# A change to a kernel

A Trainium2 kernel in raw Bass. Each change is traced through the code before it is run; then its result is given, and at the end why.

## The inputs

From the reference program:

~~~python
kernel_name = 'mk_prb_d2_jaxref_r4_36f51a'
~~~

The reference program's inputs, by name, type and shape:

~~~text
L0_attn_x: float32 [1, 2048, 512]
L0_attn_wq: float32 [512, 512]
L0_attn_wk: float32 [512, 128]
L0_attn_wv: float32 [512, 128]
L0_attn_wo: float32 [512, 512]
L0_ffn_W_up: float32 [2048, 512]
L0_ffn_W_gate: float32 [2048, 512]
L0_ffn_W_down: float32 [512, 2048]
L1_attn_Wq: float32 [512, 512]
L1_attn_bq: float32 [512]
L1_attn_Wk: float32 [512, 512]
L1_attn_bk: float32 [512]
L1_attn_Wv: float32 [512, 512]
L1_attn_bv: float32 [512]
L1_attn_Wg: float32 [512, 512]
L1_attn_bg: float32 [512]
L1_ffn_Wa: float32 [512, 1536]
L1_ffn_Wp: float32 [512, 512]
L1_ffn_w_std: float32 [16]
L1_ffn_w_rec: float32 [16]
~~~

## The kernel

This version passes the check below. Parts that the changes do not touch are left out, as marked.

~~~python
from contextlib import ExitStack
import numpy as np
import concourse.bass as bass
from concourse import mybir
F32 = mybir.dt.float32
F32R = mybir.dt.float32r
ALU = mybir.AluOpType
ACT = mybir.ActivationFunctionType
AX = mybir.AxisListType
P = 128
TOK = 2048
DIM = 512
KT = DIM // P
EXPERT = 2048
QT = TOK // P
CH = 512
NCH = TOK // CH
TPC = CH // P
NEG = -3.0e38
# ... lines 20 to 23 left out
ATTN0 = dict(HG=4, KH=1, VH=1, DH=16, VW=32, SCALE=16 ** -0.5, GROUPS=8, HALVES=2)
ATTN1 = dict(HG=2, KH=2, VH=2, DH=32, VW=32, SCALE=32 ** -0.5, GROUPS=8)
QK0 = 768
def chunk(c):
    return slice(c * CH, (c + 1) * CH)
def layernorm_steps(c, X, xh, xl, xc, sq, std, rstd, mean, var, ones_mean, eps, S, split=False):
# ... lines 30 to 47 left out
        for part in parts:
# ... lines 49 to 54 left out
        for i, part in enumerate(parts):
# ... lines 56 to 73 left out
        for part in parts:
# ... lines 75 to 78 left out
        for i, part in enumerate(parts):
# ... lines 80 to 82 left out
        for i, part in enumerate(parts):
# ... lines 84 to 86 left out
    return dict(mean=pe_mean, centre=dve_centre, square=act_square, var=pe_var, root=act_root,
                scale=dve_scale, high=act_high, low=dve_low, low_done=count(c + 1))
def product(pe, out, wh, wl, xh, xl):
    for k in range(KT):
        pe.matmul(out, wh(k), xh(k), start=k == 0, stop=False)
        pe.matmul(out, wh(k), xl(k), start=False, stop=False)
        mm = pe.matmul(out, wl(k), xh(k), start=False, stop=k == KT - 1)
    return mm
LN_SEMS = ("mean", "centred", "squared", "var", "root", "inverse", "scaled", "high", "low")
def project0(nc, keep, ln_sem, A, X, xh, xl, ones_mean, eps, masks, first, D):
    with ExitStack() as ctx:
        def sb(n, shape, dt=F32):
            return ctx.enter_context(nc.sbuf_tensor(f"p0_{n}", shape, dt))
        def psum(n, shape):
            return ctx.enter_context(nc.psum_tensor(f"p0_{n}", shape, F32))
        def sem(n):
            return keep.enter_context(nc.semaphore(f"p0_{n}"))
        COLS = QK0 + P
        PIECE = 1024
# ... lines 106 to 112 stand in the diff
        rope = [sb(f"rope{i}", [P, 2, CH]) for i in range(2)]
        sign = sb("sign", [P, 1])
        prod = sb("prod", [P, 4, CH])
        rot = [sb(f"rot{i}", [P, CH]) for i in range(2)]
        free = prod[:, 0:2, :].rearrange("p s n -> p (s n)")
        raw_mask = [free[:, 0:P], free[:, P:2 * P], free[:, 2 * P:4 * P].rearrange("p (s n) -> p s n", s=2),
# ... lines 119 to 125 stand in the diff
        root_one = sb("root_one", [P, 1])
        mean, var = psum("mean", [P, CH]), psum("var", [P, CH])
        pair = [psum(f"pair{i}", [P, 2, CH]) for i in range(2)]
        ps_v = psum("ps_v", [P, TPC, P])
# ... lines 130 to 138 left out
        high_done = sem("high_done")
        low_done = sem("low_done")
# ... lines 141 to 152 left out
        count = [0] * NO
# ... lines 154 to 392 left out
LEAD = 25
# ... lines 394 to 397 left out
def output_steps(X, o_d, z_d, w_d, y_d, HT, T, S):
# ... lines 399 to 451 left out
    def unit(pe, u, maps):
# ... lines 453 to 456 left out
        oh, ol = T["oh"][b], T["ol"][b]
        for m in maps:
# ... lines 459 to 463 left out
            pe.matmul(T["bank"][m], T["wl"][:, k, cols], oh, start=False, stop=k == KT - 1).then_inc(S["y_done"], 1)
    def add(dve, c):
        for m in range(KT):
            dve.wait_ge(S["y_done"], KT * (KT * c + KT - 1) + m + 1)
            dve.tensor_tensor(X[:, m, chunk(c)], X[:, m, chunk(c)], T["bank"][m], ALU.add).then_inc(S["added"], 1)
    def store_out(sp, c):
        if y_d is not None:
            sp.wait_ge(S["added"], KT * (c + 1))
            sp.dma_start(y_d.rearrange("(k p) n -> p k n", p=P)[:, :, chunk(c)], X[:, :, chunk(c)]).then_inc(S["y_out"], 16)
            if c == NCH - 1:
# ... lines 474 to 479 stand in the diff
    return 0 if gathered(c, t) else max(0, t + 1 - TPC * c) * P
def attention(nc, shared, stale, name, cfg, D, n_layer, neg_ident, mask, X, w_d, y_d, first):
    HG, KH, VH, DH, VW, SCALE = (cfg[k] for k in ("HG", "KH", "VH", "DH", "VW", "SCALE"))
    GROUPS, HALVES = cfg["GROUPS"], cfg["HALVES"]
    q_d, k_d, v_d, o_d, s_d, z_d, m_d = (D[f"{x}{n_layer}"] for x in "qkvoszm")
    PAIRS = HG // 2
    KC = 3 * DH
    KM = KC + 2
    ROWS = P // HALVES
    ONES0 = KC // 32 * 32
    CT = P // HG
    VD = CT // 2
    STORES = 2 * 16 * HG
    NS = 3
    NE = 6
    NZ = 4
    Z_LOAD, Z_DELAY = 6, 10
    ROWS_F = HG * TPC
# ... lines 498 to 500 left out
    BLOCKS = [(g, c, i, kc, p) for g in range(GROUPS) for c in range(NCH) for i, kc in CHUNK_BLOCKS[c] for p in range(PAIRS)]
    GROUP_BLOCKS = len(BLOCKS) // GROUPS
    LAST_BLOCK = {(g, c): n for n, (g, c, i, kc, p) in enumerate(BLOCKS)}
    FLIP_DELAY = 2 * PAIRS
    FLIP_AT = {n + 1 + FLIP_DELAY: f for f, n in enumerate(sorted(LAST_BLOCK.values()))}
# ... lines 506 to 515 stand in the diff
    def entry(n):
        return n + flips_before(n)
    def flip_entry(n):
        return min(n, len(BLOCKS)) + flips_before(n) - 1
    with ExitStack() as ctx:
        def sb(n, shape, dt=F32):
            return ctx.enter_context(nc.sbuf_tensor(f"{name}_{n}", shape, dt))
        def psum(n, shape):
            return ctx.enter_context(nc.psum_tensor(f"{name}_{n}", shape, F32))
        def sem(n):
# ... lines 526 to 537 stand in the diff
        ps_1 = [psum(f"ps_1{i}", [P, 2, CH]) for i in range(2)]
        ps_s = [psum(f"ps_s{i}", [P, CH]) for i in range(3)]
        ps_o = psum("ps_o", [P, CH])
        blank, part_init = sem("blank"), sem("part_init")
        landed, v_landed = [sem(f"landed{i}") for i in range(NS)], [sem(f"v_landed{i}") for i in range(NS)]
        scores1, taken1 = sem("scores1"), sem("taken1")
        part_max, row_high = sem("part_max"), sem("row_high")
        rows_out = [sem(f"rows_out{i}") for i in range(2)]
        rows_in = [sem(f"rows_in{i}") for i in range(2)]
# ... lines 547 to 564 left out
        PIECES = 6 * HALVES + 1
# ... lines 566 to 569 left out
        def _(sp):
            for n in LN_SEMS:
                sp.sem_clear(stale[n])
            def load(g, pieces):
                s = g % NS
                k_heads = k_d[:, g * KH:(g + 1) * KH].rearrange("s h r n -> s r h n")
                q_heads = q_d[:, g * HG:(g + 1) * HG].rearrange("s (p e) r n -> e s r p n", e=HALVES)
                moves = []
                for e in range(HALVES):
                    r0 = e * ROWS
                    for n, (k_part, q_part) in enumerate(((0, 0), (1, 0), (0, 1))):
                        part = slice(r0 + n * DH, r0 + (n + 1) * DH)
                        moves.append((k_st[s][part].bitcast(F32), k_heads[k_part]))
                        moves.append((q_st[s][part].bitcast(F32), q_heads[e, q_part]))
                for n in pieces:
                    if n < PIECES - 1:
                        sp.dma_start(*moves[n]).then_inc(landed[s], 16)
                    else:
                        sp.dma_start(v_st[s][:, :, :, :].rearrange("p h t w -> p (h t w)"), v_d[g]).then_inc(v_landed[s], 16)
# ... lines 589 to 600 left out
            def store(g, c):
                j = g * NCH + c
                sp.wait_ge(staged, j + 1)
                for h in range(HG):
                    r, n = h * CT, g * HG + h
                    sp.dma_start(s_d[n:n + 1, chunk(c)], o_sb[j % 2][r + VD:r + VD + 1, :]).then_inc(stored[j % 2], 16)
                    sp.dma_start(o_d[n * VD:(n + 1) * VD, chunk(c)], o_sb[j % 2][r:r + VD, :]).then_inc(stored[j % 2], 16)
# ... lines 608 to 614 left out
            def store_sums(g, c):
                j = g * NCH + c
# ... lines 617 to 629 stand in the diff
                if s - FINAL in range(0, 4 * KT, 4):
                    out["load_weights"](sp, (s - FINAL) // 4)
                if s + 5 in UNIT_AT:
                    load_unit(UNIT_AT[s + 5])
                if s >= len(STEP_LIST) - NU:
                    load_unit(s - len(STEP_LIST) + NU + 2 * KT)
# ... lines 636 to 665 left out
        def _(act):
# ... lines 667 to 688 left out
            stage(GROUPS - 1, NCH - 1, len(STEP_LIST) - 1)
            for u in range(2 * KT, 4 * KT):
                out["high"](act, u)
                if 2 * KT < u <= 3 * KT - 1:
                    act.wait_ge(z_out[(NCH - 1) % NZ], 16 * 2 * (u - 2 * KT))
# ... lines 694 to 700 stand in the diff
                if n % GROUP_BLOCKS == 0:
# ... lines 702 to 707 stand in the diff
                        h = 2 * p + e
                        r0, slot_h = h % HALVES * ROWS, h // HALVES
                        mm = pe.matmul(ps_1[m % 2][:, e, 0:w], q_st[s][r0:r0 + KC, slot_h, i * P:(i + 1) * P],
                                       k_st[s][r0:r0 + KC, h % KH, kc * CH:kc * CH + w], start=True, stop=True)
                else:
                    for j in range(TPC):
                        for e in (1, 0):
                            h = 2 * p + e
                            r0, slot_h = h % HALVES * ROWS, h // HALVES
                            tile = slice(c * CH + j * P, c * CH + (j + 1) * P)
                            pe.matmul(ps_1[m % 2][:, e, j * P:(j + 1) * P], q_st[s][r0:r0 + KC, slot_h, tile],
                                      k_st[s][r0:r0 + KC, h % KH, tile], start=j == 0, stop=False)
                    sel = mask["q"][0]
                    for part in range(HALVES):
                        for e in (1, 0):
                            r0 = (2 * p + e) % HALVES * ROWS
                            cols = ps_1[m % 2][:, e, :].rearrange("p (j s k) -> p s j k", j=TPC, s=HALVES)[:, part]
                            mm = pe.matmul(cols, sel[r0:r0 + ROWS, part, :], low_q[r0:r0 + ROWS, :, :],
                                           start=False, stop=part == HALVES - 1)
                mm.then_inc(scores1, 1)
            def flip(n):
                f, m = FLIP_AT[n], flip_entry(n)
                pe.wait_ge(part_max, f + 1)
                pe.wait_ge(taken1, m - 1)
                pe.matmul(ps_1[m % 2][0:ROWS_F, 0, 0:P], mx[f % 2][:, :, :].rearrange("p h i -> p (h i)"),
                          neg_ident[:, :], start=True, stop=True).then_inc(scores1, 1)
# ... lines 734 to 763 left out
            def times_v(s, c0, c1):
# ... lines 765 to 771 left out
                if (c, t) == (0, 0):
                    pe.wait_ge(v_landed[g % NS], 16 * (g // NS + 1))
# ... lines 774 to 776 left out
                first = t == 0 and (c0 == 0 or open_col(c, t) >= c0)
                for tile, cols in parts:
                    for h in range(HG):
                        mm = pe.matmul(ps_o[h * CT:h * CT + VW, cols], v_st[g % NS][:, h % VH, tile, :],
                                       ex[(s * PAIRS + h // 2) % NE][:, h % 2, cols],
# ... lines 782 to 797 stand in the diff
                    pe.wait_ge(rows_in[f % 2], ROWS_IN * (f // 2 + 1))
                for p in range(PAIRS):
                    n = SLOTS[s][p]
                    if gathered(c, t):
                        scores_gathered(s, p)
                    else:
                        scores(s, 2 * p)
# ... lines 805 to 811 stand in the diff
                            pe.wait_ge(taken1, flip_entry(LAST_ENTRY) + 1)
                        out["unit"](pe, UNIT_AT[s if first else s - 1], (0, 1) if first else (2, 3))
                    if not gathered(c, t):
                        scores(s, 2 * p + 1)
                    if 0 < s < TAIL:
                        times_v(s - 1, p * CH // PAIRS, (p + 1) * CH // PAIRS)
                if s >= TAIL:
                    times_v(s - 1, 0, CH)
            times_v(len(STEP_LIST) - 1, 0, CH)
            for u in range(2 * KT, 4 * KT):
# ... lines 822 to 829 stand in the diff
                dve.wait_ge(scores1, m + 1)
                bank = ps_1[m % 2]
                if i is not None:
                    w = min(CH, i * P - kc * CH)
                    dve.tensor_reduce(mx_part[:, 2 * p:2 * p + 2, i, kc], bank[:, :, 0:w], AX.X, ALU.max).then_inc(taken1, 1)
                else:
                    dve.tensor_reduce(mx_part[:, 2 * p:2 * p + 2, TPC * c:TPC * (c + 1), NCH],
                                      bank[:, :, :].rearrange("p e (j k) -> p e j k", j=TPC), AX.X, ALU.max).then_inc(taken1, 1)
# ... lines 838 to 842 left out
            def take_rows(n):
# ... lines 844 to 846 left out
                dve.wait_ge(scores1, m + 1)
                if f >= 2:
                    dve.wait_ge(rows_out[f % 2], 32 * (f // 2))
                dve.tensor_copy(high[:, :], bank).then_inc(row_high, 1)
                dve.wait_ge(row_high, f + 1)
                dve.tensor_tensor(low[:, :], bank, high[:, :].bitcast(F32), ALU.subtract).then_inc(taken1, 1)
            def invert(g, c):
                j = g * NCH + c
                dve.wait_ge(z_in[j % NZ], 16 * (j // NZ + 1))
# ... lines 856 to 862 stand in the diff
                    if n < len(BLOCKS):
                        maxima(n)
                        g, c, i, kc, p = BLOCKS[n]
# ... lines 866 to 891 left out
def attention_two(nc, shared, name, cfg, D, n_layer, neg_ident, mask, X, w_d, y_d, second):
    HG, DH, SCALE, GROUPS = (cfg[k] for k in ("HG", "DH", "SCALE", "GROUPS"))
    q_d, k_d, v_d, o_d, s_d, z_d, m_d = (D[f"{x}{n_layer}"] for x in "qkvoszm")
    LEAD1 = 24
    KC = 3 * DH
    KM = KC + 2
    OR = HG * DH
    NS = 3
# ... lines 900 to 902 left out
    ROWS_F = HG * TPC
# ... lines 904 to 906 left out
    FLIP_AT = {n + 3: f for f, n in enumerate(sorted(LAST_BLOCK.values()))}
    STEP_LIST = [(g, c, t) for g in range(GROUPS) for c, t in PASS2_STEPS]
# ... lines 909 to 926 left out
    with ExitStack() as ctx:
        def sb(n, shape, dt=F32):
            return ctx.enter_context(nc.sbuf_tensor(f"{name}_{n}", shape, dt))
        def psum(n, shape):
            return ctx.enter_context(nc.psum_tensor(f"{name}_{n}", shape, F32))
        def sem(n):
            return shared(f"at_{n}")
        q_st = [second["q"]] + [sb(f"q{i}", [P, HG, TOK], F32R) for i in range(1, NS)]
        k_st = [second["k"]] + [sb(f"k{i}", [P, HG, TOK], F32R) for i in range(1, NS)]
        v_st = [second["v"]] + [sb(f"v{i}", [P, HG, QT, DH]) for i in range(1, NS)]
# ... lines 937 to 941 left out
        mx_part = sb("mx_part", [P, HG, QT, NCH])
        mx = [sb(f"mx{i}", [P, HG, TPC]) for i in range(2)]
        rows = [[sb(f"rows{i}_{s}", [ROWS_F, P], F32R) for s in range(2)] for i in range(2)]
        z = [sb(f"z{i}", [P, ZN]) for i in range(NZ)]
        zr = [sb(f"zr{i}", [P, ZN]) for i in range(NZ)]
        ps_1 = [psum(f"ps_1{i}", [P, HG, CH]) for i in range(2)]
        ps_s = [psum(f"ps_s{i}", [P, CH]) for i in range(3)]
        ps_o = psum("ps_o", [P, CH])
        blank, part_init = sem("blank"), sem("part_init")
        landed, v_landed = [sem(f"landed{i}") for i in range(NS)], [sem(f"v_landed{i}") for i in range(NS)]
        scores1, taken1, sums_taken = sem("scores1"), sem("taken1"), sem("sums_taken")
        part_max, row_high = sem("part_max"), sem("row_high")
        rows_out = [sem(f"rows_out{i}") for i in range(2)]
        rows_in = [sem(f"rows_in{i}") for i in range(2)]
# ... lines 956 to 978 left out
        PIECES = 7
# ... lines 980 to 983 left out
            def load(g, pieces):
                s = g % NS
                k_heads = k_d[:, g * HG:(g + 1) * HG].rearrange("s h r n -> s r h n")
                q_heads = q_d[:, g * HG:(g + 1) * HG].rearrange("s h r n -> s r h n")
                moves = []
                for n, (k_part, q_part) in enumerate(((0, 0), (1, 0), (0, 1))):
                    part = slice(n * DH, (n + 1) * DH)
                    moves.append((k_st[s][part].bitcast(F32), k_heads[k_part]))
                    moves.append((q_st[s][part].bitcast(F32), q_heads[q_part]))
                for n in pieces:
                    if n < PIECES - 1:
                        sp.dma_start(*moves[n]).then_inc(landed[s], 16)
                    else:
                        sp.dma_start(v_st[s][:, :, :, :].rearrange("p h t w -> p (h t w)"), v_d[g]).then_inc(v_landed[s], 16)
# ... lines 998 to 1149 left out
            def max_scores(n):
                g, i, kc = BLOCKS[n]
                s = g % NS
                m = entry(n)
                w = min(CH, (i + 1) * P - kc * CH)
                if (i, kc) == (0, 0):
                    pe.wait_ge(landed[s], LOADS * (g // NS + 1))
                if m >= 2:
                    taken(m - 1)
                diagonal = kc == i // TPC
                for h in range(HG):
                    mm = pe.matmul(ps_1[m % 2][:, h, 0:w], q_st[s][0:KC, h, i * P:(i + 1) * P],
                                   k_st[s][0:KC, h, kc * CH:kc * CH + w], start=True, stop=not diagonal)
                    if diagonal:
                        mm = pe.matmul(ps_1[m % 2][:, h, w - P:w], sel[:, 0, :], low_q[:, :], start=False, stop=True)
                mm.then_inc(scores1, 1)
            def flip(n):
                f, m = FLIP_AT[n], flip_entry(n)
                pe.wait_ge(part_max, f + 1)
                taken(m - 1)
                pe.matmul(ps_1[m % 2][0:ROWS_F, 0, 0:P], mx[f % 2][:, :, :].rearrange("p h i -> p (h i)"),
                          neg_ident[:, :], start=True, stop=True).then_inc(scores1, 1)
# ... lines 1172 to 1225 left out
            def spin(count, out):
                for _ in range(count):
                    pe.matmul(out, sel[:, 0, :], k_st[0][:, 0, 0:CH], start=True, stop=True)
# ... lines 1229 to 1257 left out
        def _(dve):
# ... lines 1259 to 1330 left out
            dve.wait_ge(scores2, len(STEP_LIST) * HG + 1)
            out["invert_last"](dve, z_last, ps_s[0][OR:P, :])
            for u in range(2 * KT + 2, 3 * KT + 1):
                out["norm"](dve, u)
                out["low"](dve, u)
            out["add"](dve, 2)
            for u in range(3 * KT + 1, 4 * KT - 1):
                out["norm"](dve, u)
                out["low"](dve, u)
# ... lines 1340 to 1346 stand in the diff
        def psum(n, shape):
            return ctx.enter_context(nc.psum_tensor(f"mlp_{n}", shape, F32))
        def sem(n):
            return keep.enter_context(nc.semaphore(f"mlp_{n}"))
        QUARTERS, ET = 4, EXPERT // P // 4
        STEPS_Q = NCH * ET
        raw = [sb(f"raw{i}", [P, KT, CH]) for i in range(2)]
        w = [[sb(f"w{i}_{b}", [P, KT, CH], F32R) for i in range(3)] for b in range(2)]
        s = sb("s", [P, 3])
        half, nhalf = sb("half", [P, 3]), sb("nhalf", [P, 3])
        out_scale = sb("out_scale", [P, 1])
        act_up = [sb(f"act_up{i}", [P, CH]) for i in range(2)]
# ... lines 1359 to 1366 stand in the diff
        scale = sem("scale")
        shifted = sem("shifted")
        quantised = sem("quantised")
        up_done, gate_done = sem("up_done"), sem("gate_done")
        silu_done = sem("silu_done")
        hid_done = sem("hid_done")
        high_done = sem("high_done")
# ... lines 1374 to 1383 stand in the diff
        @block.sync
        def _(sp):
            views = [D["wup"].rearrange("(k p) e -> p k e", p=P), D["wgate"].rearrange("(k p) e -> p k e", p=P)]
            def load(n):
                q, i = n // 3 % QUARTERS, n % 3
                src = views[i][:, :, chunk(q)] if i < 2 else D["wdown"][chunk(q), :].rearrange("(e p) d -> p e d", p=P)
                if n >= 2:
                    sp.wait_ge(quantised, made(n - 2))
                sp.dma_start(raw[n % 2][:, :, :], src).then_inc(raw_in[n % 2], 16)
            for n in range(4):
                load(n)
# ... lines 1395 to 1403 stand in the diff
                last = pool.memset(rows.bitcast(F32), 1.0)
            last.then_inc(blank, 1)
            pool.wait_ge(blank, 1)
            for i, mask in enumerate(half_masks):
                if i > 0:
                    pool.wait_ge(part_init, i)
                pool.tensor_copy(first["low"][:, i], mask[:, :].unsqueeze(1).to_broadcast([P, TPC, P // 2])).then_inc(part_init, 1)
# ... lines 1411 to 1474 stand in the diff
            dve.wait_ge(scale, 1)
            dve.tensor_scalar(half[:, :], s[:, :], 0.5, None, ALU.mult).then_inc(scale, 1)
            dve.tensor_scalar(nhalf[:, :], s[:, :], -0.5, None, ALU.mult).then_inc(scale, 1)
            dve.tensor_tensor(out_scale[:, :], s[:, 1:2], s[:, 2:3], ALU.mult).then_inc(scale, 1)
            dve.wait_ge(scale, 4)
            def quantise(b, i, source, part, before):
                target, x = w[b][i][:, part[0], part[1]], source[:, part[0], part[1]]
                dve.tensor_scalar(target, x, half[:, i:i + 1], -1.0, ALU.is_gt, ALU.add).then_inc(shifted, 1)
                dve.wait_ge(shifted, before + 1)
# ... lines 1484 to 1490 stand in the diff
                last.then_inc(y_taken, 1)
            for i in range(3):
                dve.wait_ge(raw_in[i % 2], 16 * (i // 2 + 1))
                for e in range(ET):
# ... lines 1495 to 1521 stand in the diff
            return ctx.enter_context(nc.sbuf_tensor(f"gc_{n}", shape, dt))
        def psum(n, shape):
            return ctx.enter_context(nc.psum_tensor(f"gc_{n}", shape, F32))
        def sem(n):
            return keep.enter_context(nc.semaphore(f"gc_{n}"))
        MAPS = 4
        NB = 6
        xc, sq = sb("xc", [P, KT, CH]), sb("sq", [P, KT, CH])
        std, rstd = sb("std", [P, CH]), sb("rstd", [P, CH])
        HK = KT // 2
        PIECES = MAPS * 2
# ... lines 1533 to 1540 left out
        gate = sb("gate", [P, CH])
# ... lines 1542 to 1544 left out
        bank = [psum(f"bank{i}", [P, CH]) for i in range(NB)]
# ... lines 1546 to 1552 left out
        mapped = sem("mapped")
        key_done, gate_done = sem("key_done"), sem("gate_done")
# ... lines 1555 to 1684 left out
        def sb(n, shape, dt=F32):
            return ctx.enter_context(nc.sbuf_tensor(f"p1_{n}", shape, dt))
        def psum(n, shape):
            return ctx.enter_context(nc.psum_tensor(f"p1_{n}", shape, F32))
        def sem(n):
            return keep.enter_context(nc.semaphore(f"p1_{n}"))
        H, DH, TAIL = 16, 32, 8
        NO, NB = 4, 4
# ... lines 1693 to 1701 left out
        oh = [sb(f"oh{i}", [P, CH], F32R) for i in range(NO)]
        ol = [sb(f"ol{i}", [P, CH], F32R) for i in range(NO)]
        v_sb = [sb(f"v{i}", [P, H, DH]) for i in range(2)]
        bank = [psum(f"bank{i}", [P, CH]) for i in range(NB)]
        v_bank = [psum(f"v_bank{i}", [P, DIM]) for i in range(2)]
        w_in = [sem(f"w_in{i}") for i in range(2)]
        blank = reused["at_blank"]
        landed, v_landed = reused["at_landed0"], reused["at_v_landed0"]
# ... lines 1710 to 1715 left out
        mapped = sem("mapped")
        high_done, low_done = sem("high_done"), sem("low_done")
# ... lines 1718 to 1845 left out
def build(nc, D):
    def scratch(name, shape):
        D[name] = nc.dram_tensor(name, shape, F32, kind="Internal").ap()
    for n, cfg in enumerate((ATTN0, ATTN1)):
        G, HG = cfg["GROUPS"], cfg["HG"]
# ... lines 1851 to 1857 left out
    with ExitStack() as keep, ExitStack() as ctx:
        def sb(n, shape, dt=F32):
            return ctx.enter_context(nc.sbuf_tensor(n, shape, dt))
        reused = {}
        def shared(n):
            if n not in reused:
                reused[n] = keep.enter_context(nc.semaphore(n))
            return reused[n]
# ... lines 1866 to 1870 left out
        X = sb("X", [P, KT, TOK])
        ones_mean, eps = sb("ones_mean", [P, P]), sb("eps", [P, 1])
        neg_ident = sb("neg_ident", [P, P])
        A = {"abs_sums": sb("abs_sums", [P, 3])}
        H = P // 2
        sel = sb("mask_sel", [P, 1, P], F32R)
        after, before = sb("mask_after", [P, P], F32R), sb("mask_before", [P, P], F32R)
        sel_k, sel_q = sb("mask_sel_k", [P, 2, P], F32R), sb("mask_sel_q", [P, 2, P], F32R)
        half_k, half_q = sb("mask_half_k", [P, H], F32R), sb("mask_half_q", [P, H], F32R)
        masks = {1: dict(k=(sel, after), q=(sel, before)), 2: dict(k=(sel_k, half_k), q=(sel_q, half_q))}
# ... lines 1881 to 1887 stand in the diff
        first["loads"] = []
        for e in range(2):
            for n, (k_part, q_part) in enumerate(((0, 0), (1, 0), (0, 1))):
# ... lines 1891 to 1902 stand in the diff
        second = {n: ctx.enter_context(nc.sbuf_tensor(f"second_{n}", shape, dt)) for n, shape, dt in
                  (("q", T1, F32R), ("k", T1, F32R), ("v", [P, ATTN1["HG"], QT, DH1], F32), ("w", [P, KT, DIM], F32))}
        second["v_in"] = keep.enter_context(nc.semaphore("p1_v_in"))
        second["blank"] = second["k"][3 * DH1:P]
# ... lines 1907 to 1932 left out
    std, low = head * 24 + np.arange(24)[None, :], head * 8 + np.arange(8)[None, :]
    cols = np.concatenate([np.concatenate([std, 1280 + low], 1).reshape(-1),
                           np.concatenate([384 + std, 1408 + low], 1).reshape(-1), np.arange(768, 1280)])
# ... lines 1936 to 1953 left out
    D = {n[3:]: nc.dram_tensor(n, v.shape, mybir.dt.from_np(v.dtype), kind="ExternalInput").ap()
         for n, v in arrays.items()}
# ... lines 1956 to 1959 left out
~~~

## The check

Each version is built for the chip and then run in the instruction-level simulator with its race detector on. The run must end, and the outputs must be finite and agree with the reference within bounds. A version can fail by a data race, a semaphore race, a deadlock, NaN or inf, wrong values, a read of memory that it has not written, or a refusal by the build. The simulator fills memory that was never written with NaN and refuses most reads of bytes that still belong to an earlier tile.

## Change 1, to the kernel above

~~~diff
--- before.py
+++ after.py
@@ -106,7 +106,7 @@
         NO = 3
         SPIN, SPIN_MEAN, SPIN_ROOT = 4, 1, 5
         xc, sq = sb("xc", [P, KT, CH]), sb("sq", [P, KT, CH])
-        std, rstd = first["v"][:, 0, :, :].rearrange("p t w -> p (t w)"), sb("rstd", [P, CH])
+        std, rstd = first["space"][:, :], sb("rstd", [P, CH])
         w_raw = [sb(f"w_raw{i}", [P, COLS]) for i in range(2)]
         wh = first["q"][:, :, :].rearrange("p h n -> p (h n)")[:, 0:KT * COLS].rearrange("p (k n) -> p k n", k=KT)
         wl = sb("wl", [P, KT, COLS], F32R)
@@ -119,7 +119,7 @@
                     free[:, 4 * P:6 * P].rearrange("p (s n) -> p s n", s=2),
                     free[:, 6 * P:6 * P + P // 2], free[:, 6 * P + P // 2:7 * P]]
         ol = [first["k"][:, 0, chunk(i)] for i in range(NO)]
-        oh = [first["k"][:, 0, chunk(NO)], first["low"][:, :, :, :].rearrange("p n j q -> p (n j q)")] +             [sb(f"oh{i}", [P, CH], F32R)[:, :] for i in range(2, NO)]
+        oh = [first["k"][:, 0, chunk(NO)], first["low"][:, :, :, :].rearrange("p n j q -> p (n j q)")] +             [first["row_space"][:, :, :].rearrange("p n q -> p (n q)")]
         v_sb = [sb(f"v{i}", [P, 8, TPC, 32]) for i in range(2)]
         piece = [sb(f"piece{i}", [P, PIECE]) for i in range(2)]
         parts = sb("parts", [P, 3, 8])
@@ -474,6 +474,93 @@
                 sp.wait_ge(S["y_out"], 16 * NCH)
     return dict(load_last=load_last, invert_last=invert_last, norm_last=norm_last, load_weights=load_weights, load_unit=load_unit, weights_high=weights_high, weights_low=weights_low,
                 norm=norm, high=high, low=low, unit=unit, add=add, store_out=store_out)
+def opening_maxima(first, shared, bank, neg_ident, mask, m_d):
+    HG, DH, HALVES = (ATTN0[k] for k in ("HG", "DH", "HALVES"))
+    PAIRS, KC, ROWS, ROWS_F = HG // 2, 3 * DH, P // HALVES, HG * TPC
+    q_st, k_st, mx_part, mx, rows = (first[n] for n in ("q", "k", "mx_part", "mx", "rows"))
+    low_q = first["low"][:, 1]
+    landed, scores1, taken1 = (shared(f"at_{n}") for n in ("landed0", "scores1", "taken1"))
+    part_max, row_high = shared("at_part_max"), shared("at_row_high")
+    rows_out, rows_in = [[shared(f"at_{n}{i}") for i in range(2)] for n in ("rows_out", "rows_in")]
+    blocks = [(c, i, kc, p) for c in range(NCH)
+              for i, kc in [(i, kc) for i in range(TPC * c, TPC * (c + 1)) for kc in range(c + 1) if i * P > kc * CH] + [(None, c)]
+              for p in range(PAIRS)]
+    last_block = {c: n for n, (c, i, kc, p) in enumerate(blocks)}
+    flip_at = {n + 1 + 2 * PAIRS: c for c, n in last_block.items()}
+    entries = []
+    for n in range(LEAD * PAIRS):
+        if n in flip_at:
+            entries.append((flip_at[n], None))
+        entries.append((None, n))
+    place = {n: m for m, (c, n) in enumerate(entries) if n is not None}
+    flip_place = {c: m for m, (c, n) in enumerate(entries) if n is None}
+    def pe_entry(pe, m):
+        flip, n = entries[m]
+        if m == 0:
+            pe.wait_ge(landed, 16 * len(first["loads"]))
+            pe.wait_ge(shared("at_blank"), 1)
+            pe.wait_ge(shared("at_part_init"), 3)
+        else:
+            pe.wait_ge(taken1, m)
+        if n is None:
+            pe.wait_ge(part_max, flip + 1)
+            pe.matmul(bank[0:ROWS_F, 0, 0:P], mx[flip % 2][:, :, :].rearrange("p h i -> p (h i)"), neg_ident[:, :],
+                      start=True, stop=True).then_inc(scores1, 1)
+            return
+        c, i, kc, p = blocks[n]
+        if i is not None:
+            w = min(CH, i * P - kc * CH)
+            for e in (1, 0):
+                h = 2 * p + e
+                r0, slot_h = h % HALVES * ROWS, h // HALVES
+                mm = pe.matmul(bank[:, e, 0:w], q_st[r0:r0 + KC, slot_h, i * P:(i + 1) * P],
+                               k_st[r0:r0 + KC, 0, kc * CH:kc * CH + w], start=True, stop=True)
+        else:
+            for j in range(TPC):
+                for e in (1, 0):
+                    h = 2 * p + e
+                    r0, slot_h = h % HALVES * ROWS, h // HALVES
+                    tile = slice(c * CH + j * P, c * CH + (j + 1) * P)
+                    pe.matmul(bank[:, e, j * P:(j + 1) * P], q_st[r0:r0 + KC, slot_h, tile], k_st[r0:r0 + KC, 0, tile],
+                              start=j == 0, stop=False)
+            for part in range(HALVES):
+                for e in (1, 0):
+                    r0 = (2 * p + e) % HALVES * ROWS
+                    cols = bank[:, e, :].rearrange("p (j s k) -> p s j k", j=TPC, s=HALVES)[:, part]
+                    mm = pe.matmul(cols, mask["q"][0][r0:r0 + ROWS, part, :], low_q[r0:r0 + ROWS, :, :],
+                                   start=False, stop=part == HALVES - 1)
+        mm.then_inc(scores1, 1)
+    def dve_entry(dve, m):
+        flip, n = entries[m]
+        dve.wait_ge(scores1, m + 1)
+        if n is None:
+            high, low = rows[flip % 2]
+            source = bank[0:ROWS_F, 0, 0:P]
+            dve.tensor_copy(high[:, :], source).then_inc(row_high, 1)
+            dve.wait_ge(row_high, flip + 1)
+            dve.tensor_tensor(low[:, :], source, high[:, :].bitcast(F32), ALU.subtract).then_inc(taken1, 1)
+            return
+        c, i, kc, p = blocks[n]
+        if i is not None:
+            w = min(CH, i * P - kc * CH)
+            dve.tensor_reduce(mx_part[:, 2 * p:2 * p + 2, i, kc], bank[:, :, 0:w], AX.X, ALU.max).then_inc(taken1, 1)
+        else:
+            dve.tensor_reduce(mx_part[:, 2 * p:2 * p + 2, TPC * c:TPC * (c + 1), NCH],
+                              bank[:, :, :].rearrange("p e (j k) -> p e j k", j=TPC), AX.X, ALU.max).then_inc(taken1, 1)
+        if last_block[c] == n:
+            dve.wait_ge(taken1, m + 1)
+            dve.tensor_reduce(mx[c % 2][:, :, :], mx_part[:, :, TPC * c:TPC * (c + 1), :], AX.X, ALU.max)\
+                .then_inc(part_max, 1)
+    def sp_rows(sp, c):
+        sp.wait_ge(taken1, flip_place[c] + 1)
+        for part in range(2):
+            sp.dma_start(m_d[c, part], rows[c % 2][part][:, :].bitcast(F32)).then_inc(rows_out[c % 2], 16)
+        sp.wait_ge(rows_out[c % 2], 32)
+        m_half = m_d[c].rearrange("s (p e i) q -> e s p (i q)", p=HG // HALVES, e=HALVES)
+        for e in range(HALVES):
+            r0 = e * ROWS + KC
+            sp.dma_start(q_st[r0:r0 + 2, :, chunk(c)].bitcast(F32), m_half[e]).then_inc(rows_in[c % 2], 16)
+    return dict(entries=entries, flips=sorted(flip_place), pe=pe_entry, dve=dve_entry, rows=sp_rows)
 def gathered(c, t):
     return t == TPC * c + TPC - 1
 def open_col(c, t):
@@ -506,10 +593,10 @@
     LAST_ENTRY = max(FLIP_AT)
     STEP_LIST = [(g, c, t) for g in range(GROUPS) for c, t in PASS2_STEPS]
     FINAL = len(STEP_LIST) - STEPS
+    FILLED = 6
     TAIL = FINAL + 23
     UNIT_AT = {TAIL + 2 * u: u for u in range(2 * KT)}
     SLOTS = {s: range((s + LEAD) * PAIRS, (s + LEAD + 1) * PAIRS) for s in range(len(STEP_LIST))}
-    SLOTS[-1] = range(0, LEAD * PAIRS)
     LAST_STEP = {s: (g, c) for s, (g, c, t) in enumerate(STEP_LIST) if t == TPC * c + TPC - 1}
     def flips_before(n):
         return sum(at <= n for at in FLIP_AT)
@@ -526,12 +613,10 @@
             return shared(f"at_{n}")
         q_st = [first["q"]] + [sb(f"q{i}", [P, HG // HALVES, TOK], F32R) for i in range(1, NS)]
         k_st = [first["k"]] + [sb(f"k{i}", [P, KH, TOK], F32R) for i in range(1, NS)]
-        v_st = [first["v"]] + [sb(f"v{i}", [P, VH, QT, VW]) for i in range(1, NS)]
+        v_st = [sb(f"v{i}", [P, VH, QT, VW]) for i in range(NS)]
         ex = [sb(f"ex{i}", [P, 2, CH]) for i in range(NE)]
         o_sb = [sb(f"o{i}", [P, CH]) for i in range(2)]
-        mx_part = sb("mx_part", [P, HG, QT, NCH + 1])
-        mx = [sb(f"mx{i}", [P, HG, TPC]) for i in range(2)]
-        rows = [[sb(f"rows{i}_{s}", [ROWS_F, P], F32R) for s in range(2)] for i in range(2)]
+        mx_part, mx, rows = (first[n] for n in ("mx_part", "mx", "rows"))
         z = [sb(f"z{i}", [P, ZN]) for i in range(NZ)]
         zr = [sb(f"zr{i}", [P, ZN]) for i in range(NZ)]
         low_k, low_q = first["low"][:, 0], first["low"][:, 1]
@@ -617,13 +702,14 @@
                 sp.wait_ge(inverse, j + 1)
                 sp.dma_start(z_d.rearrange("(g h) (c m n) -> g c h m n", h=HG, c=NCH, n=ZN)[g, c], zr[j % NZ][:, :])\
                     .then_inc(z_out[j % NZ], 16)
+            load(0, [PIECES - 1])
             sp.wait_ge(blank, 2)
             load(1, range(PIECES))
             def load_unit(u):
                 c, k = u // KT, u % KT
                 sp.wait_ge(z_out[c % NZ], 16 * (2 * k + 2))
                 out["load_unit"](sp, u)
-            for s in range(-1, len(STEP_LIST)):
+            for s in range(len(STEP_LIST)):
                 for n in SLOTS.get(s, ()):
                     if n in FLIP_AT:
                         put_rows(FLIP_AT[n], n)
@@ -694,7 +780,7 @@
                     out["load_unit"](act, u + NU - 1)
         @block.tensor
         def _(pe):
-            def max_scores(n):
+            def max_scores(n, fill=0):
                 g, c, i, kc, p = BLOCKS[n]
                 s = g % NS
                 m = entry(n)
@@ -702,6 +788,8 @@
                     pe.wait_ge(landed[s], LOADS * (g // NS + 1))
                 if m >= 2:
                     pe.wait_ge(taken1, m - 1)
+                for _ in range(fill):
+                    pe.matmul(ps_1[m % 2][:, 0, :], mask["k"][0][:, 0, :], k_st[s][:, 0, 0:CH], start=True, stop=True)
                 if i is not None:
                     w = min(CH, i * P - kc * CH)
                     for e in (1, 0):
@@ -782,16 +870,6 @@
                                        start=first, stop=gathered(c, t) and cols.stop == CH)
                 if c1 == CH:
                     mm.then_inc(pv_done, 1)
-            def spin(count, out):
-                for _ in range(count):
-                    pe.matmul(out, mask["k"][0][:, 0, :], k_st[0][:, 0, 0:CH], start=True, stop=True)
-            pe.wait_ge(part_init, 3)
-            pe.wait_ge(blank, 1)
-            for n in SLOTS[-1]:
-                if n in FLIP_AT:
-                    flip(n)
-                max_scores(n)
-                spin(3, ps_s[0][:, :])
             for s, (g, c, t) in enumerate(STEP_LIST):
                 if t == 0:
                     f = g * NCH + c
@@ -805,7 +883,7 @@
                     if n in FLIP_AT:
                         flip(n)
                     if n < len(BLOCKS):
-                        max_scores(n)
+                        max_scores(n, 2 if s < FILLED else 0)
                     if p == 1 and (s in UNIT_AT or s - 1 in UNIT_AT):
                         first = s in UNIT_AT
                         if s == TAIL:
@@ -822,8 +900,6 @@
                 out["unit"](pe, u, range(KT))
         @block.vector
         def _(dve):
-            dve.memset(mx_part[:, :, :, :], NEG).then_inc(part_init, 1)
-            dve.wait_ge(part_init, 3)
             def maxima(n):
                 g, c, i, kc, p = BLOCKS[n]
                 m = entry(n)
@@ -856,7 +932,7 @@
                 if j >= NZ:
                     dve.wait_ge(z_out[j % NZ], 16 * (j // NZ))
                 dve.reciprocal(zr[j % NZ][:, :], z[j % NZ][:, :]).then_inc(inverse, 1)
-            for s in range(-1, len(STEP_LIST)):
+            for s in range(len(STEP_LIST)):
                 for n in SLOTS.get(s, ()):
                     if n in FLIP_AT:
                         take_rows(n)
@@ -1340,7 +1416,7 @@
             out["norm_last"](dve, z_last)
             out["low"](dve, 4 * KT - 1)
             out["add"](dve, 3)
-def ternary_mlp(nc, keep, shared, A, X, xh, xl, ones_mean, first, half_masks, D):
+def ternary_mlp(nc, keep, shared, A, X, xh, xl, ones_mean, first, half_masks, neg_ident, mask, D):
     with ExitStack() as ctx:
         def sb(n, shape, dt=F32):
             return ctx.enter_context(nc.sbuf_tensor(f"mlp_{n}", shape, dt))
@@ -1359,8 +1435,8 @@
         hid = act_up
         hh = [sb(f"hh{i}", [P, CH], F32R) for i in range(2)]
         hl = [sb(f"hl{i}", [P, CH], F32R) for i in range(2)]
-        ps_u = [psum(f"ps_u{i}", [P, CH]) for i in range(2)]
-        ps_g = [psum(f"ps_g{i}", [P, CH]) for i in range(2)]
+        ps_u, ps_g = psum("ps_u", [P, CH]), psum("ps_g", [P, CH])
+        ps_max = psum("ps_max", [P, 2, CH])
         ps_y = psum("ps_y", [P, KT, CH])
         raw_in = [sem(f"raw_in{i}") for i in range(2)]
         scale_sum = sem("scale_sum")
@@ -1374,10 +1450,19 @@
         low_done = sem("low_done")
         down_done = sem("down_done")
         y_taken = sem("y_taken")
-        blank, part_init = shared("at_blank"), shared("at_part_init")
-        landed, v_landed = shared("at_landed0"), shared("at_v_landed0")
-        LEAD = 2
-        MAT_Q = 3
+        blank, part_init, landed = (shared(f"at_{n}") for n in ("blank", "part_init", "landed0"))
+        maxima = opening_maxima(first, shared, ps_max, neg_ident, mask, D["m0"])
+        STEPS_ALL = QUARTERS * STEPS_Q
+        place = {}
+        for q in range(2, QUARTERS):
+            for n in range(STEPS_Q):
+                c, e = n // ET, n % ET
+                if q < QUARTERS - 1 and e == 2 and c < 3:
+                    continue
+                for point in ("gate",) if e == 0 and c > 0 else ("up", "gate"):
+                    if len(place) < len(maxima["entries"]):
+                        place[q * STEPS_Q + n, point] = len(place)
+        assert len(place) == len(maxima["entries"])
         def made(n):
             return ET * (n + 1) if n < 3 else 3 * ET + n - 2
         block = ctx.enter_context(nc.Block())
@@ -1395,9 +1480,12 @@
             sp.wait_ge(blank, 1)
             for dst, src in first["loads"]:
                 sp.dma_start(dst, src).then_inc(landed, 16)
-            sp.dma_start(first["v"][:, :, :, :].rearrange("p h t w -> p (h t w)"), D["v0"][0]).then_inc(v_landed, 16)
-            for n in range(4, 3 * QUARTERS + 3):
+            for n in range(4, 3 * QUARTERS):
                 load(n)
+            for c in maxima["flips"]:
+                maxima["rows"](sp, c)
+            for i in range(2):
+                sp.wait_ge(shared(f"at_rows_in{i}"), 32)
         @block.gpsimd
         def _(pool):
             for rows in first["blank"]:
@@ -1411,64 +1499,62 @@
         @block.tensor
         def _(pe):
             pe.matmul(ps_y[:, 0, 0:3], ones_mean[:, :], A["abs_sums"][:, :], start=True, stop=True).then_inc(scale_sum, 1)
-            pe.sem_inc(down_done, LEAD)
             pe.wait_ge(scale, 4)
-            def quantised_first(it, b, c, i, e):
-                if b == 0 and c == 0:
-                    pe.wait_ge(quantised, it * (made(8) - (ET * i + e + 1)) + (ET * i + e + 1))
-            def up_gate(it, q, b, c, e):
-                n = c * ET + e
+            def quantised_first(q, c, i, e):
+                if q == 0 and c == 0:
+                    pe.wait_ge(quantised, ET * i + e + 1)
+            def mapped(s, i, bank, done):
+                q, n = s // STEPS_Q, s % STEPS_Q
+                c, e = n // ET, n % ET
                 cols = slice(e * P, (e + 1) * P)
-                for i, (bank, free, done) in enumerate(((ps_u, silu_done, up_done), (ps_g, hid_done, gate_done))):
-                    quantised_first(it, b, c, i, e)
-                    pe.wait_ge(free, q * STEPS_Q + (n - 1 + LEAD))
-                    for k in range(KT):
-                        pe.matmul(bank[n % 2][:, :], w[b][i][:, k, cols], xh[:, k, chunk(c)], start=k == 0, stop=False)
-                        mm = pe.matmul(bank[n % 2][:, :], w[b][i][:, k, cols], xl[:, k, chunk(c)],
-                                       start=False, stop=k == KT - 1)
-                    mm.then_inc(done, 1)
-            def down(it, q, b, c, e):
-                n = c * ET + e
-                quantised_first(it, b, c, 2, e)
-                pe.wait_ge(low_done, q * STEPS_Q + (n + 1 + LEAD))
-                if e == 0:
-                    pe.wait_ge(y_taken, q * NCH + (c + LEAD))
+                quantised_first(q, c, i, e)
+                for k in range(KT):
+                    pe.matmul(bank[:, :], w[q % 2][i][:, k, cols], xh[:, k, chunk(c)], start=k == 0, stop=False)
+                    mm = pe.matmul(bank[:, :], w[q % 2][i][:, k, cols], xl[:, k, chunk(c)], start=False, stop=k == KT - 1)
+                mm.then_inc(done, 1)
+            def down(s):
+                q, n = s // STEPS_Q, s % STEPS_Q
+                c, e = n // ET, n % ET
+                quantised_first(q, c, 2, e)
+                pe.wait_ge(low_done, s + 1)
+                if e == 0 and s > 0:
+                    pe.wait_ge(y_taken, q * NCH + c)
                 for m in range(KT):
                     cols = slice(m * P, (m + 1) * P)
-                    pe.matmul(ps_y[:, m, :], w[b][2][:, e, cols], hh[n % 2][:, :], start=e == 0, stop=False)
-                    mm = pe.matmul(ps_y[:, m, :], w[b][2][:, e, cols], hl[n % 2][:, :], start=False, stop=e == ET - 1)
+                    pe.matmul(ps_y[:, m, :], w[q % 2][2][:, e, cols], hh[n % 2][:, :], start=e == 0, stop=False)
+                    mm = pe.matmul(ps_y[:, m, :], w[q % 2][2][:, e, cols], hl[n % 2][:, :], start=False, stop=e == ET - 1)
                 mm.then_inc(down_done, 1)
-            with pe.Fori(0, QUARTERS // 2) as it:
-                for b in range(2):
-                    q = it * 2 + b
-                    if b == 1:
-                        pe.wait_ge(quantised, it * (2 * MAT_Q) + made(5))
-                    steps = [(c, e) for c in range(NCH) for e in range(ET)]
-                    for n, (c, e) in enumerate(steps):
-                        up_gate(it, q, b, c, e)
-                        if n > 0:
-                            down(it, q, b, *steps[n - 1])
-                    down(it, q, b, *steps[-1])
+            for s in range(STEPS_ALL):
+                if s % STEPS_Q == 0 and s > 0:
+                    pe.wait_ge(quantised, made(3 * (s // STEPS_Q) + 2))
+                if s > 0:
+                    pe.wait_ge(silu_done, s)
+                mapped(s, 0, ps_u, up_done)
+                if (s, "up") in place:
+                    maxima["pe"](pe, place[s, "up"])
+                if s > 0:
+                    pe.wait_ge(hid_done, s)
+                mapped(s, 1, ps_g, gate_done)
+                if (s, "gate") in place:
+                    maxima["pe"](pe, place[s, "gate"])
+                if s > 0:
+                    down(s - 1)
+            down(STEPS_ALL - 1)
         @block.scalar
         def _(act):
-            act.sem_inc(silu_done, LEAD)
             act.wait_ge(scale, 4)
-            with act.Fori(0, QUARTERS // 2) as it:
-                for b in range(2):
-                    q = it * 2 + b
-                    for n in range(STEPS_Q):
-                        done = q * STEPS_Q + (n + 1)
-                        act.wait_ge(up_done, done)
-                        act.wait_ge(low_done, q * STEPS_Q + (n - 1 + LEAD))
-                        act.activation(act_up[n % 2][:, :], ps_u[n % 2][:, :], ACT.Silu, scale=s[:, 0:1])\
-                            .then_inc(silu_done, 1)
-                        act.wait_ge(hid_done, done + LEAD)
-                        act.wait_ge(down_done, q * STEPS_Q + (n - 1 + LEAD))
-                        act.activation(hh[n % 2][:, :], hid[n % 2][:, :], ACT.Copy).then_inc(high_done, 1)
+            for n in range(STEPS_ALL):
+                act.wait_ge(up_done, n + 1)
+                if n >= 2:
+                    act.wait_ge(low_done, n - 1)
+                act.activation(act_up[n % 2][:, :], ps_u[:, :], ACT.Silu, scale=s[:, 0:1]).then_inc(silu_done, 1)
+                act.wait_ge(hid_done, n + 1)
+                if n >= 2:
+                    act.wait_ge(down_done, n - 1)
+                act.activation(hh[n % 2][:, :], hid[n % 2][:, :], ACT.Copy).then_inc(high_done, 1)
         @block.vector
         def _(dve):
-            for counter in (hid_done, low_done, y_taken):
-                dve.sem_inc(counter, LEAD)
+            dve.memset(first["mx_part"][:, :, :, :], NEG).then_inc(part_init, 1)
             dve.wait_ge(scale_sum, 1)
             dve.tensor_scalar(s[:, :], ps_y[:, 0, 0:3], 1.0 / EXPERT, QUANT_EPS, ALU.mult, ALU.add)\
                 .then_inc(scale, 1)
@@ -1484,7 +1570,7 @@
                 dve.scalar_tensor_tensor(out=target, in0=x, scalar=nhalf[:, i:i + 1], in1=target.bitcast(F32),
                                          op0=ALU.is_ge, op1=ALU.add).then_inc(quantised, 1)
             def add_chunk(q, c):
-                dve.wait_ge(down_done, q * STEPS_Q + ((c + 1) * ET + LEAD))
+                dve.wait_ge(down_done, q * STEPS_Q + (c + 1) * ET)
                 for m in range(KT):
                     last = dve.scalar_tensor_tensor(out=X[:, m, chunk(c)], in0=ps_y[:, m, :], scalar=out_scale[:, 0:1],
                                                     in1=X[:, m, chunk(c)], op0=ALU.mult, op1=ALU.add)
@@ -1495,27 +1581,25 @@
                     cols = slice(e * P, (e + 1) * P)
                     part = (slice(0, KT), cols) if i < 2 else (slice(e, e + 1), slice(0, DIM))
                     quantise(0, i, raw[i % 2], part, i * ET + e)
-            with dve.Fori(0, QUARTERS // 2) as it:
-                for b in range(2):
-                    q = it * 2 + b
-                    for n in range(STEPS_Q):
-                        c, e = n // ET, n % ET
-                        done = q * STEPS_Q + (n + 1)
-                        dve.wait_ge(silu_done, done + LEAD)
-                        dve.wait_ge(gate_done, done)
-                        dve.wait_ge(low_done, q * STEPS_Q + (n + LEAD))
-                        dve.tensor_tensor(hid[n % 2][:, :], ps_g[n % 2][:, :], act_up[n % 2][:, :], ALU.mult)\
-                            .then_inc(hid_done, 1)
-                        dve.wait_ge(high_done, done)
-                        dve.tensor_tensor(hl[n % 2][:, :], hid[n % 2][:, :], hh[n % 2][:, :].bitcast(F32),
-                                          ALU.subtract).then_inc(low_done, 1)
-                        if e == 0 and c > 0:
-                            add_chunk(q, c - 1)
-                        if e == 2 and c < 3:
-                            m = MAT_Q * (b + 1) + c
-                            dve.wait_ge(raw_in[m % 2], it * (16 * MAT_Q) + 16 * (m // 2 + 1))
-                            quantise(1 - b, c, raw[m % 2], (slice(0, KT), slice(0, CH)), it * (2 * MAT_Q) + (made(m) - 1))
-                    add_chunk(q, NCH - 1)
+            for n in range(STEPS_ALL):
+                q, c, e = n // STEPS_Q, n % STEPS_Q // ET, n % ET
+                if (n, "up") in place:
+                    maxima["dve"](dve, place[n, "up"])
+                dve.wait_ge(silu_done, n + 1)
+                dve.wait_ge(gate_done, n + 1)
+                dve.tensor_tensor(hid[n % 2][:, :], ps_g[:, :], act_up[n % 2][:, :], ALU.mult).then_inc(hid_done, 1)
+                if (n, "gate") in place:
+                    maxima["dve"](dve, place[n, "gate"])
+                dve.wait_ge(high_done, n + 1)
+                dve.tensor_tensor(hl[n % 2][:, :], hid[n % 2][:, :], hh[n % 2][:, :].bitcast(F32),
+                                  ALU.subtract).then_inc(low_done, 1)
+                if e == 0 and n > 0:
+                    add_chunk((n - 1) // STEPS_Q, (n - 1) % STEPS_Q // ET)
+                if e == 2 and c < 3 and q + 1 < QUARTERS:
+                    m = 3 * (q + 1) + c
+                    dve.wait_ge(raw_in[m % 2], 16 * (m // 2 + 1))
+                    quantise(1 - q % 2, c, raw[m % 2], (slice(0, KT), slice(0, CH)), made(m) - 1)
+            add_chunk(QUARTERS - 1, NCH - 1)
 def gated_cumsum(nc, keep, ln_sem, X, xh, xl, ones_mean, eps, second, D):
     with ExitStack() as ctx:
         def sb(n, shape, dt=F32):
@@ -1881,7 +1965,7 @@
         made = dict(neg_ident=neg_ident, sel=sel, made=(after, before, sel_k, sel_q, half_k, half_q))
         early = ctx.enter_context(ExitStack())
         first = {n: early.enter_context(nc.sbuf_tensor(f"first_{n}", shape, dt)) for n, shape, dt in
-                 (("q", [P, 2, TOK], F32R), ("k", [P, 1, TOK], F32R), ("v", [P, 1, QT, ATTN0["VW"]], F32), ("low", [P, 2, TPC, H], F32R))}
+                 (("q", [P, 2, TOK], F32R), ("k", [P, 1, TOK], F32R), ("low", [P, 2, TPC, H], F32R))}
         DH0 = ATTN0["DH"]
         k_first = D["k0"][:, 0:1].rearrange("s h r n -> s r h n")
         q_first = D["q0"][:, 0:4].rearrange("s (p e) r n -> e s r p n", e=2)
@@ -1891,12 +1975,20 @@
                 part = slice(e * H + n * DH0, e * H + (n + 1) * DH0)
                 first["loads"].append((first["k"][part].bitcast(F32), k_first[k_part]))
                 first["loads"].append((first["q"][part].bitcast(F32), q_first[e, q_part]))
+        HG0 = ATTN0["HG"]
+        first["space"] = early.enter_context(nc.sbuf_tensor("first_space", [P, CH], F32))
+        first["row_space"] = early.enter_context(nc.sbuf_tensor("first_rows", [P, 4, P], F32R))
+        n_part = HG0 * QT * (NCH + 1)
+        first["mx_part"] = first["space"][:, 0:n_part].rearrange("p (h i k) -> p h i k", h=HG0, i=QT)
+        first["mx"] = [first["space"][:, n_part + HG0 * TPC * i:n_part + HG0 * TPC * (i + 1)]
+                       .rearrange("p (h i) -> p h i", h=HG0) for i in range(2)]
+        first["rows"] = [[first["row_space"][0:HG0 * TPC, 2 * i + s, :] for s in range(2)] for i in range(2)]
         first["blank"] = [first["k"][e * H + 32:e * H + H] for e in range(2)]
         with ExitStack() as inner:
             xh = inner.enter_context(nc.sbuf_tensor("xh0", [P, KT, TOK], F32R))
             xl = inner.enter_context(nc.sbuf_tensor("xl0", [P, KT, TOK], F32R))
             project0(nc, keep, ln_sem, A, X, xh, xl, ones_mean, eps, made, first, D)
-            ternary_mlp(nc, keep, shared, A, X, xh, xl, ones_mean, first, (half_k, half_q), D)
+            ternary_mlp(nc, keep, shared, A, X, xh, xl, ones_mean, first, (half_k, half_q), neg_ident, masks[2], D)
         attention(nc, shared, norm_sems, "a0", ATTN0, D, 0, neg_ident, masks[2], X, D["wo"], None, first)
         early.close()
         DH1, T1 = ATTN1["DH"], [P, ATTN1["HG"], TOK]
~~~

### Trace

1. Hunks in order.
   - `project0`: `std` moves to `first["space"]`, and the third `oh` moves to `first["row_space"]`.
   - New `opening_maxima` uses `scores1`, `taken1`, `part_max`, `row_high`, `rows_out`, `rows_in`, one two-bank PSUM tensor and `m0`.
   - `attention`: `SLOTS[-1]` goes, `v_st[0]` becomes local, `mx_part, mx, rows` come from `first`, v loads on SP, and two filler matmuls are added while `s < FILLED`. The PE prologue waits, the DVE memset and its `part_init` wait go.
   - `ternary_mlp`: `ps_u`, `ps_g` become single, `ps_max` is new, the loops are unrolled, loads stop at 11, and DVE starts with a memset of `mx_part` that increments `part_init`.
   - `build`: `first` loses `v` and gains the two spaces.

2. Entry count. With PAIRS = 2, c=0 gives 4*2 = 8 blocks, c=1 gives 16, c=2 gives 24, c=3 gives 32. `last_block` is 7, 23, 47, 79, so flips fall at n = 12, 28, 52, 84. Below 50 there are two flips, hence 52 entries. Placement: q=2 has 10 steps of two points and 3 of one, 23. q=3 has 13 of two and 3 of one, 29. Total 52, and the assert holds.

3. Handover. In `attention`, n=50 has `entry` 52, waits `taken1 >= 51` and uses `ps_1[0]`; DVE waits `scores1 >= 53`. The opening leaves both counters at 52. Flip 2 waits `rows_out[0] >= 32`, and `sp_rows` left exactly 32. Counts agree.

4. PSUM: `ps_u` 1 bank, `ps_g` 1, `ps_max` 2, `ps_y` 4, total 8. Fits.

5. Do the single banks race? PE waits `silu_done >= s` before `ps_u` and `hid_done >= s` before `ps_g`; ACT and DVE increment these after reading. For `ps_max`, entry m waits `taken1 >= m` and DVE waits `scores1 >= m + 1`. Each bank alternates strictly.

6. Deadlock? At s=4, PE runs up(4), gate(4), any entries, then down(3), needing `low_done >= 4`, which DVE trip 3 gives. DVE trip 4 reaches `add_chunk(0, 0)` and waits `down_done >= 4`, which down(3) gives. At s=32, entry 0 is issued after up(32) and DVE takes it before waiting for `gate_done`; entry 1 follows gate(32) and is taken after `hid_done`. At s=63 the final `down(63)` waits `low_done >= 64`, and the last `add_chunk` waits `down_done >= 64`. No cycle appears.

7. Quantised weights. At s=16 PE waits `made(5)` = 15: 12 for the first quarter plus 3. Trip n=2 rewrites `w[1]` with m=3 and `before` 12. At n=18, `w[0]` is rewritten after `add_chunk` at n=16 waited `down_done >= 16`. The last needed load, m=11, has `raw_in[1] >= 96`, six odd loads. Consistent.

8. `mx_part` fill. It takes 4*16*5 = 320 floats and the two `mx` add 32, inside 512. DVE's memset precedes the reduces; DVE no longer waits directly, but PE entry 0 waits `part_init >= 3` and DVE waits on PE's `scores1`. The memset is thereby complete before any reduce, which the Trainium skill's VectorE page says the DRAIN alone would not guarantee.

9. Flips. Rows go to `m_d[c]` after `taken1 >= flip_place + 1`, are read back only after both stores (`rows_out >= 32`), and land in rows 48-49 and 112-113 of `q_st`. The maxima matmuls read rows 0:48 and 64:112. No overlap. SP waits for both `rows_in`.

10. `v_st[0]` and fillers. `load(0, [12])` gives `v_landed[0]` its 16, which `times_v` waits for. Fillers at s = 0..5 are n = 50..61, all group 0, so they read `k_st[0]`: loaded rows plus rows 48..63 of each half blanked to one. Every partition is written. The real matmul then starts with `start=True`.

11. Space in the MLP: X 32768, xh/xl 65536, raw 16384, w 49152, act_up/hh/hl 12288, `first` 30720, small MLP tensors 40, printed globals 5136. Sum 212024 bytes against about 208 KiB. It fits by the printed lines, narrowly; lines 1866 to 1870 are left out.

12. `part_init` in the MLP. Pool's lines are `if i > 0: pool.wait_ge(part_init, i)` and a `tensor_copy(...).then_inc(part_init, 1)` for i = 0 and 1. Before the change the third increment came in `attention`, after this block, so value 1 could only mean Pool's copy 0. Now `dve.memset(first["mx_part"]...).then_inc(part_init, 1)` is DVE's first instruction in the same block. Does anything order it against Pool's wait for 1? Pool's preceding wait is on `blank`, incremented by Pool itself; DVE waits for nothing first.

13. Follow it: DVE's memset raises `part_init` to 1 while Pool still blanks k rows. After issuing copy 0, Pool meets `wait_ge(part_init, 1)` already satisfied by DVE, though copy 0 may be incomplete. On another schedule copy 0's increment satisfies it. Two unordered engines can meet one partial wait. The Trainium skill's GPSIMD page warns that consecutive Pool instructions do not form a barrier, so the wait was Pool's only ordering. The data survives, since `first["low"][:, 0]` and `[:, 1]` are disjoint and PE waits for the full 3. The ambiguity of the semaphore stays.

14. Weighing. Data ordering, counts, banks and values close. The one open fault is the wait for 1 on `part_init`, which DVE's new increment can meet instead of Pool's. It occurs at the start of the MLP block and needs no rare schedule. The forecast is a semaphore race; the remaining doubt is whether a harmless ambiguity is reported, and the narrow space.

Verdict before the run: it fails with a semaphore race (chance of passing: 33 in 100).

### Result

The version failed with a semaphore race.

~~~text
SemaphoreRace: Pool (I-1296) waits for semaphore $157 at_part_init >= 1, which can be met by DVE (I-3660) (incremented it to 1) and also by Pool (I-1294) (incremented it to 2): on hardware the wait may pass after either.
~~~

## Trying a fix

Step 13 found it: Pool (I-1296) is its `pool.wait_ge(part_init, 1)`, Pool (I-1294) is copy 0, which raised `at_part_init` to 2, and DVE (I-3660) is the `mx_part` memset, which raised it to 1. The memset's increment needs ordering after both copies.

~~~diff
--- before.py
+++ after.py
@@ -1555,5 +1555,4 @@
         @block.vector
         def _(dve):
-            dve.memset(first["mx_part"][:, :, :, :], NEG).then_inc(part_init, 1)
             dve.wait_ge(scale_sum, 1)
             dve.tensor_scalar(s[:, :], ps_y[:, 0, 0:3], 1.0 / EXPERT, QUANT_EPS, ALU.mult, ALU.add)\
@@ -1582,4 +1581,6 @@
                     part = (slice(0, KT), cols) if i < 2 else (slice(e, e + 1), slice(0, DIM))
                     quantise(0, i, raw[i % 2], part, i * ET + e)
+            dve.wait_ge(part_init, 2)
+            dve.memset(first["mx_part"][:, :, :, :], NEG).then_inc(part_init, 1)
             for n in range(STEPS_ALL):
                 q, c, e = n // STEPS_Q, n % STEPS_Q // ET, n % ET
~~~

Values 1 and 2 of `part_init` now come only from Pool, and DVE adds the third after waiting for 2, so Pool's wait has one source. Pool needs nothing from DVE here, and PE first needs 3 at step 32, so no cycle arises. The memset still precedes every reduce through PE and `scores1`. No space or count changes; the doubt is a second fault in the new handover or in left-out lines. Chance of passing: 83 in 100.

The patched version passed the check.

The pass confirms that Pool's wait now has one source and that no second fault shows in the simulator; it was not run on a chip. "needs ordering after both copies" is too strong: ordered after copy 0's increment, the one Pool's wait counts, the memset's increment would already be safe. The wait for 2 also holds DVE for copy 1, an order that Pool's wait does not need. `dve.wait_ge(part_init, 1)` there would do by the code, untested.

## Why change 1 failed

An increment that could meet a wait instead of the increments it counted is safe only when ordered after that wait or after the increments it counted; the message shows DVE's was neither. Before the change the memset stood in `attention`, called after `ternary_mlp`. By the code, a chip would likely not be harmed (not run): copy 1 reads nothing that copy 0 writes, their outputs are disjoint, and PE waits for all three increments.

The trace in hindsight. The forecast was right. Steps 12 and 13 decided it, and both hold. The counts of steps 2, 3, 7 and 11 also hold on a recount. Step 11 left lines 1866 to 1870 open; the failing version reached the simulator, so its space sufficed. Step 14's doubt, "whether a harmless ambiguity is reported", is settled: it is. The trace named no second fault, and the patched version passes with the same entries, banks and rows, which supports steps 2 to 7, 9 and 10 in the simulator only. It supports step 8 as well, since DVE still does the fill, though later in the block than step 8 had it.

To carry over. When an increment of a shared semaphore is added or moved, list every wait on that semaphore for less than the full count and check that the increment, where the wait does not count it, is ordered after the wait, or after the increments that the wait counts. PE's wait for the full count protects the data that PE reads here, but such a wait does not make the partial waits unambiguous to this checker.
